# A change to a kernel

A Trainium2 kernel in raw Bass. Each change is traced through the code before it is run; then its result is given, and at the end why.

## The inputs

From the reference program:

~~~python
kernel_name = 'mk_lm_tower_d2_tok_ids512_r4_8be05c'
~~~

The reference program's inputs, by name, type and shape:

~~~text
x: int32 [4, 512]
L0_tok_W_emb: float32 [128, 50257]
L0_tok_W_pos: float32 [512, 128]
L0_attn_edge_index: int32 [2, 8192]
L0_attn_edge_attr: float32 [8192, 3]
L0_attn_q_w: float32 [128, 128]
L0_attn_q_b: float32 [128]
L0_attn_k_w: float32 [128, 128]
L0_attn_k_b: float32 [128]
L0_attn_v_w: float32 [128, 128]
L0_attn_v_b: float32 [128]
L0_attn_o_w: float32 [128, 128]
L0_attn_o_b: float32 [128]
L0_attn_eb_w: float32 [8, 3]
L0_attn_eb_b: float32 [8]
L0_ffn_Wg: float32 [128, 16]
L0_ffn_bg: float32 [16]
L0_ffn_We: float32 [16, 128, 128]
L0_ffn_be: float32 [16, 128]
L1_attn_W_in: float32 [128, 512]
L1_attn_conv_w: float32 [256, 4]
L1_attn_conv_b: float32 [256]
L1_attn_W_xproj: float32 [256, 40]
L1_attn_W_dt: float32 [8, 256]
L1_attn_b_dt: float32 [256]
L1_attn_A_log: float32 [256, 16]
L1_attn_D: float32 [256]
L1_attn_W_out: float32 [256, 128]
L1_attn_gamma: float32 [128]
L1_attn_beta: float32 [128]
L1_ffn_gate_w: float32 [128, 16]
L1_ffn_w1: float32 [16, 128, 512]
L1_ffn_b1: float32 [16, 512]
L1_ffn_w2: float32 [16, 512, 128]
L1_ffn_b2: float32 [16, 128]
L1_ffn_sw1: float32 [128, 512]
L1_ffn_sb1: float32 [512]
L1_ffn_sw2: float32 [512, 128]
L1_ffn_sb2: float32 [128]
~~~

## The kernel

This version passes the check below. Parts that the changes do not touch are left out, as marked.

~~~python
from contextlib import ExitStack
import numpy as np
import concourse.bass as bass
from concourse import mybir
F32 = mybir.dt.float32
BF16 = mybir.dt.bfloat16
F16 = mybir.dt.float16
I32 = mybir.dt.int32
U32 = mybir.dt.uint32
ACT = mybir.ActivationFunctionType
ALU = mybir.AluOpType
AX = mybir.AxisListType
P = 128
B, N, D = 4, 512, 128
T = B * N
NT = T // P
TB = N // P
H, HD = 8, 16
G = 4
NG = H // G
EDGES = 8192
EPS = 1e-5
EXPERTS0 = 16
DI, DS, DR, DC = 256, 16, 8, 4
NH = DI // P
E1, HID = 16, 512
CAP = T // E1
HC = HID // P
FAR = 1024.0
Q_PART = (0, 0, 0, 1, 1, 2)
K_PART = (0, 1, 2, 0, 1, 0)
NTERM = len(Q_PART)
Q_RUNS = ((0, 3, 0, 0), (3, 2, 1, 0), (5, 1, 2, 0))
K_RUNS = ((0, 3, 0, 1), (3, 2, 0, 1), (5, 1, 0, 0))
STACK_LOADS = len(Q_RUNS) + len(K_RUNS)
ROW_CB = NTERM * HD
ROW_MAX = ROW_CB + 3
ROWS_A, ROWS_B = ROW_MAX, ROW_MAX + 3
UNITS = B * H
QKV_BANK = (0, 3, 2, 5)
LAG = 7
SPAN = 1024
NSPAN = T // SPAN
SU = 4
ROUTE = D + E1
BITS = 30
STEPS = BITS // 2
LAST_NORMS = [("own", 0), ("own", 1), ("own", 2), ("next", 0), ("own", 3), ("next", 1), ("next", 2), ("next", 3)]
AHEAD = 5
A1, B1 = 16, 8
def slots():
# ... lines 52 to 55 left out
        def score(t, u=u, now=now):
            if u < UNITS:
                now.append(("score", u, t))
        def when(first, step, kind, count, v=v, now=now):
            if v >= first and (v - first) % step == 0 and (v - first) // step < count:
                now.append((kind, (v - first) // step, 0))
        score(0)
        if 0 <= v - G < UNITS:
            now.append(("pv", (v - G) // G, (v - G) % G))
        score(1)
        if u % G == 0 and 0 < u <= UNITS:
            now.append(("turn_max", u // G - 1, 0))
        if 0 <= v < UNITS:
            now.append(("prob", v, 0))
        score(2)
        if 0 <= v < UNITS:
            now.append(("prob", v, 1))
        score(3)
        if u < 2:
            now.append(("qkv", u + 2, 0))
        if 2 <= u < 4:
            now.append(("parts", u, 0))
        when(2 * G, G, "turn_out", UNITS // G)
        when(H + G + 2, H, "turn_back", B)
        when(H + G + 3, H, "project", B)
        when(H + G + 4, H, "normalise", B)
        when(H + G + 6, H, "norm", B)
        out.append(now)
    last = [["gate 0"], [], [], [], ["pick 0"], [], [],
            ["select 0", "select 1", "update 0", "update 1"],
            ["renorm 0", "expand 0", "renorm 1"], [], [],
            ["conv 0 0", "gate 1", "expand 1", "conv 0 1", "smooth 0", "pick 1", "conv 1 0", "select 2", "select 3",
             "update 2", "update 3", "reduce 0", "renorm 2", "renorm 3", "relu 0", "conv 1 1", "expand 2", "smooth 1",
             "expand 3", "conv 2 0", "reduce 1", "conv 2 1", "smooth 2", "relu 1", "conv 3 0", "reduce 2",
             "conv 3 1", "smooth 3", "relu 2"]]
    for now, more in zip(out[UNITS + LAG - 1:], last):
        for piece in more:
            kind, k, *half = piece.split()
            now.append((kind, int(k), int(half[0]) if half else 0))
    return out
SLOTS = slots()
X_BANK = (7, 7, 6, 7)
DT_BANK = (6, 5, 6, 0, 4, 5, 6, 7)
BANK_USES = ("turn_max", "turn_out", "turn_back", "project", "norm")
NORMED = {piece: k for k, piece in enumerate((p for now in SLOTS for p in now if p[0] in ("normalise", "renorm")),
                                             B + 1)}
BANK_USE = {piece: k for k, piece in enumerate(p for now in SLOTS for p in now if p[0] in BANK_USES)}
def tower_kernel(nc, ids, emb, pos, edges, wanted, absent, attrs, ebw, ident, identb, ones,
                 wq, wk, wv, wo, qb, kb, vb, ob,
                 lane, wg0, bg0, we0, be0,
                 w_in, conv_w, conv_b, w_x, c_pick, w_dt, b_dt, a_log, d_skip, w_out, gamma, beta,
                 gate_w, w1, b1, w2, b2, sw1, sb1, sw2, sb2,
                 same_expert, bit_values, before, onesb, run_start, a_iota, b_iota, tile_of, own_expert, own_a,
                 out):
    ctx = ExitStack()
    with ctx:
        def sb(name, shape, dt=F32, stack=ctx):
            return stack.enter_context(nc.sbuf_tensor(name, shape, dt))
        def sem(name):
            return ctx.enter_context(nc.semaphore(name))
        def dram(name, shape, dt=F32):
            return nc.dram_tensor(name, shape, dt, kind="Internal").ap()
        h = sb("h", [P, NT, D])
        xn = sb("xn", [P, NT, D])
        xT = sb("xT", [P, T])
        stats = sb("stats", [P, NT, 6])
        mv = sb("mv", [P, NT, 2])
        rstd = sb("rstd", [P, NT])
# ... lines 124 to 139 left out
        bdt_sb = sb("bdt_sb", [P, NH])
        a_sb = sb("a_sb", [P, NH, DS])
        ds_sb = sb("ds_sb", [P, NH])
        wout_sb = sb("wout_sb", [P, NH, D])
        gamma_sb = sb("gamma_sb", [P, D])
        beta_sb = sb("beta_sb", [P, D])
        ps = ctx.enter_context(nc.psum_tensor("ps", [P, 8, 512], F32))
# ... lines 147 to 201 left out
        sz = sb("sz", [P, NH, T], F32, mam)
        xc = sb("xc", [P, NH, T], F32, mam)
        dt = sb("dt", [P, NH, T], F32, mam)
        dtx = sb("dtx", [P, NH, T], F32, mam)
        dbl_mem = sb("dbl_mem", [P, 2, SPAN], F32, mam)
        dbl = dbl_mem[0:32].rearrange("p k n -> p (k n)")
        c_stack = sb("c_stack", [P, T], BF16, mam)
        c_mid = sb("c_mid", [P, B, N], BF16, mam)
        a_neg = sb("a_neg", [P, NH, DS], F32, mam)
        d_diag = sb("d_diag", [P, NH, P], F32, mam)
        decay = sb("decay", [P, 4, SPAN], F32, mam)
        drive = sb("drive", [P, 4, SPAN], F32, mam)
        state = sb("state", [P, 2, SPAN], F32, mam)
        read_out = sb("read_out", [P, 4, SPAN], F32, mam)
        conv = [a.rearrange("p k (j n) -> p k j n", n=N) for a in (read_out[:, 0:2], state[:])]
        b_mem = sb("b_mem", [P, 2, SPAN], F32, mam)
        b_row = (b_mem[:, 0, :], b_mem[:, 1, :], dbl_mem[:, 0, :], dbl_mem[:, 1, :])
        mam.close()
# ... lines 220 to 310 left out
        pads_set, xz_full, xi_done, z_done = sem("pads_set"), sem("xz_full"), sem("xi_done"), sem("z_done")
        conv_done, xc_done = sem("conv_done"), sem("xc_done")
        beta_added = sem("beta_added")
        c_rest_done, c_mid_done = sem("c_rest_done"), sem("c_mid_done")
        late_mid_done, late_c_done = sem("late_mid_done"), sem("late_c_done")
        dbl_full, dbl_done, c_cast, c_done = (
            sem(n) for n in ("dbl_full", "dbl_done", "c_cast", "c_done"))
        b_out = sem("b_out")
        dt_full, dt_abs, dt_relu, dt_log, dt_done, dtx_done = (
            sem(n) for n in ("dt_full", "dt_abs", "dt_relu", "dt_log", "dt_done", "dtx_done"))
        diag_done, edge_zero = sem("diag_done"), sem("edge_zero")
        row_b_in = [sem(f"row_b_in{j}") for j in range(SU)]
# ... lines 323 to 345 left out
        def tile_cols(i):
            return slice(i * P, (i + 1) * P)
# ... lines 348 to 361 left out
        def _(sp):
# ... lines 363 to 393 left out
            for g in range(UNITS // G):
# ... lines 395 to 398 left out
                if g == 1:
                    for dst, src in ((win_sb, w_in), (cw_sb, conv_w), (cvb_sb, conv_b), (wx_sb, w_x),
                                     (pick_sb, c_pick), (wdt_sb, w_dt), (bdt_sb, b_dt), (a_sb, a_log),
                                     (ds_sb, d_skip), (wout_sb, w_out), (gamma_sb, gamma), (beta_sb, beta)):
                        sp.dma_start(dst[:], src).then_inc(mamba_in, 16)
            def row_of(q, i, j):
                sp.wait_ge(drive_full, i * (NH * SU) + (q * NH * DS + NH * (j + 1)))
                sp.dma_start(b_row[j],
                             b_d[bass.ds(i * SU + j, 1), q * SPAN:(q + 1) * SPAN].partition_broadcast(P)
                             ).then_inc(row_b_in[j], 16)
            for b in range(B):
# ... lines 410 to 442 left out
        def _(pool):
# ... lines 444 to 447 left out
            def gather_tokens(b):
                for i in range(b * TB, (b + 1) * TB):
                    pool.indirect_dma_start(h[:, i, :], None, emb,
                                            bass.IndirectOffsetOnAxis(ids_sb[:, i:i + 1], 0)).then_inc(emb_in[b], 16)
# ... lines 452 to 502 left out
            for b in range(2):
                cols, rest, mid = slice(b * N, (b + 1) * N), c_rest[:, b, :], c_mid[:, b, :]
                pool.wait_ge(c_rest_done, b + 1)
                if not b:
                    pool.wait_ge(beta_added, 1)
# ... lines 508 to 515 left out
            for q in range(NSPAN):
# ... lines 517 to 523 left out
                with pool.Fori(0, DS // SU) as i:
                    for j in range(SU):
                        pool.wait_ge(row_b_in[j], i * 16 + (q * DS // SU + 1) * 16)
                        for half in range(NH):
                            n = NH * j + half
                            pool.wait_ge(dtx_done, NH * q + half + 1)
                            pool.wait_ge(scanned, i * (NH * SU) + (q * NH * DS + n + 1))
                            nc.gpsimd.tensor_tensor(drive[:, n % 4, :], dtx[:, half, q * SPAN:(q + 1) * SPAN],
                                                    b_row[j], ALU.mult).then_inc(drive_full, 1)
            for norm, b in LAST_NORMS:
# ... lines 534 to 544 left out
            def gather_rows(e):
                if e % B1 == 0:
                    pool.wait_ge(idx_done, e // B1 + 1)
                if e >= AHEAD:
                    pool.wait_ge(rows_turned, e - AHEAD + 1)
                pool.indirect_dma_start(rows[:, e, :], None, route_d,
                                        bass.IndirectOffsetOnAxis(idx_t[:, e:e + 1], 0)).then_inc(rows_in[e % AHEAD], 16)
            def add_rows(e):
                k = e // 2
                pool.wait_ge(routed_done, e + 1)
                if k:
                    pool.wait_ge(added[e % 2], 16 * k)
                elif e:
                    pool.wait_ge(zeroed, 17)
                else:
                    pool.wait_ge(base_out, 16)
                pool.indirect_dma_start((out, odd_d)[e % 2], bass.IndirectOffsetOnAxis(idx_t[:, e:e + 1], 0),
                                        routed[:, e, :], None, compute_op=ALU.add).then_inc(added[e % 2], 16)
# ... lines 563 to 571 left out
        def _(act):
            steps = [0]
            def link(ins):
                steps[0] += 1
                ins.then_inc(act_step, 1)
                act.wait_ge(act_step, steps[0])
            act.wait_ge(proj_in, 128)
            link(nc.scalar.mul(qb4[:], qb_sb[:], 1.0 / HD ** 0.5))
            def xT_copy(b):
                act.wait_ge(turned, b + 1)
                nc.scalar.copy(xT[:, b * N:(b + 1) * N], ps[:, 6 + b % 2, :]).then_inc(xT_done, 1)
            def qk_parts(b):
                act.wait_ge(qkv_full, b + 1)
                if b >= 2:
                    act.wait_ge(parts_done, b - 1)
                nc.scalar.activation(qk[:, b % 2, 0, :], ps[:, QKV_BANK[b], :], ACT.Identity, bias=qb4[:],
                                     scale=1.0 / HD ** 0.5)
                link(nc.scalar.activation(qk[:, b % 2, 1, :], ps[:, QKV_BANK[b] + 1, :], ACT.Identity,
                                          bias=kb_sb[:]))
                if b >= 2:
                    act.wait_ge(parts_out[b - 2], 16)
                nc.scalar.copy(qk_part[:, b % 2, :, 0, :], qk[:, b % 2]).then_inc(part_cast, 1)
                act.wait_ge(part_rest, b + 1)
                nc.scalar.copy(qk_part[:, b % 2, :, 1, :], qk_rest[:]).then_inc(part_cast, 1)
            xT_copy(0)
            xT_copy(1)
            qk_parts(0)
            qk_parts(1)
            xT_copy(2)
            xT_copy(3)
            act.wait_ge(cb_turned, 1)
            nc.scalar.copy(cb_row[:], ps[0:3 * H * TB, 7, 0:P // 2].bitcast(BF16)).then_inc(cb_rows, 1)
            def silus(b):
                act.wait_ge(xz_full, 2 * b + 1)
                for half in range(NH):
                    ins = nc.scalar.copy(xi[:, half, b, DC - 1:], ps[:, 2 + half, :])
                ins.then_inc(xi_done, 1)
                act.wait_ge(xz_full, 2 * b + 2)
                for half in range(NH):
                    ins = nc.scalar.activation(sz[:, half, b * N:(b + 1) * N], ps[:, 2 + NH + half, :], ACT.Silu)
                ins.then_inc(z_done, 1)
            def conv_silu(b):
                for half in range(NH):
                    act.wait_ge(conv_done, NH * b + half + 1)
                    nc.scalar.activation(xc[:, half, b * N:(b + 1) * N], conv[b % 2][:, half, 1, :], ACT.Silu,
                                         bias=cvb_sb[:, half:half + 1]).then_inc(xc_done, 1)
            def projected(b):
                act.wait_ge(dbl_full, b + 1)
                nc.scalar.copy(dbl[:, b * N:(b + 1) * N], ps[0:32, X_BANK[b], :]).then_inc(dbl_done, 1)
                nc.scalar.copy(c_stack[:, b * N:(b + 1) * N], ps[:, X_BANK[b], :]).then_inc(c_cast, 1)
            def dt_abs_of(b):
                for half in range(NH):
                    k = NH * b + half
                    act.wait_ge(dt_full, k + 1)
                    nc.scalar.activation(dt[:, half, b * N:(b + 1) * N], ps[:, DT_BANK[k], :], ACT.Abs,
                                         bias=bdt_sb[:, half:half + 1]).then_inc(dt_abs, 1)
            for now in SLOTS:
                for piece in now:
                    kind, k, j = piece
                    if kind in ("turn_max", "turn_back", "norm"):
                        act.wait_ge(bank_full, BANK_USE[piece] + 1)
                    if kind == "qkv":
                        qk_parts(k)
                    if kind == "turn_max":
                        if k >= 2:
                            act.wait_ge(max_in[k % 2], 16 * (k // 2))
                        nc.scalar.copy(nmax_row[:, k % 2, :],
                                       ps[0:3 * G * TB, 7, 0:P // 2].bitcast(BF16)).then_inc(bank_read, 1)
                    if kind == "prob":
                        g, hh = k // G, k % G
                        if hh == 0 and j == 0 and g >= 2:
                            act.wait_ge(pv_full, g - 1)
                        act.wait_ge(expo_full, 2 * k + j + 1)
                        nc.scalar.activation(probs[:, g % 2, hh, 2 * j:2 * j + 2, :],
                                             ps[:, 2 + 2 * j:4 + 2 * j, :], ACT.Exp).then_inc(expo_read, 1)
                    if kind == "pv" and j == G - 1:
                        act.wait_ge(pv_full, k + 1)
                        nc.scalar.copy(oT[:, k % 2, :], ps[:, 6, :]).then_inc(pv_read, 1)
                    if kind == "turn_back":
                        nc.scalar.copy(onT[:], ps[:, 7, :]).then_inc(bank_read, 1)
                    if kind == "norm":
                        nc.scalar.activation(xT[:, k * N:(k + 1) * N], ps[:, 7, :], ACT.Copy,
                                             accum_out=pooled[:, k:k + 1]).then_inc(bank_read, 1)
                    if kind == "gate":
                        act.wait_ge(gate_full, 2 * k + 2)
                        nc.scalar.activation(small[:, 32:48], small[:, 16:32], ACT.Exp, bias=small[:, 80:81],
                                             accum_out=small[:, 81:82]).then_inc(gate_exp, 1)
                    if kind == "renorm":
                        act.wait_ge(turned3, k + 1)
                        nc.scalar.copy(xT[:, k * N:(k + 1) * N], ps[:, k % 2, :]).then_inc(xT3_done, 1)
                    if kind == "expand":
                        silus(k)
                    if kind == "smooth":
                        conv_silu(k)
                    if kind == "reduce":
                        projected(k)
                        dt_abs_of(k)
            def log_of(q):
                act.wait_ge(dt_abs, NH * 2 * (q + 1))
                for half in range(NH):
                    d_ = dt[:, half, q * SPAN:(q + 1) * SPAN]
                    ins = nc.scalar.activation(d_, d_, ACT.Exp, scale=-1.0)
                if q == 0:
                    link(nc.scalar.activation(a_neg[:], a_sb[:], ACT.Exp))
                    link(nc.scalar.mul(a_neg[:], a_neg[:], -1.0))
                else:
                    link(ins)
                for half in range(NH):
                    d_ = dt[:, half, q * SPAN:(q + 1) * SPAN]
                    nc.scalar.activation(d_, d_, ACT.Ln, bias=1.0).then_inc(dt_log, 1)
            def decay_of(q, i, n):
                j, half = n // NH, n % NH
                act.wait_ge(dt_done, NH * q + half + 1)
                act.wait_ge(scanned, i * (NH * SU) + (q * NH * DS + n + 1))
                nc.scalar.activation(
                    decay[:, n % 4, :].rearrange("p (b n) -> p b n", n=N)[:, :, 1:],
                    dt[:, half, q * SPAN:(q + 1) * SPAN].rearrange("p (b n) -> p b n", n=N)[:, :, 1:],
                    ACT.Exp, scale=a_neg[:, half, bass.ds(i * SU + j, 1)]).then_inc(decay_full, 1)
            log_of(0)
            projected(3)
            act.wait_ge(edge_zero, 1)
            dt_abs_of(3)
            for n in range(NH * SU):
                decay_of(0, 0, n)
            log_of(1)
            for b in range(2, B):
                act.wait_ge(c_rest_done, b + 1)
                nc.scalar.copy(c_stack[64:96, b * N:(b + 1) * N], c_rest[64:96, b, :]).then_inc(late_mid_done, 1)
                nc.scalar.copy(c_mid[96:128, b, :], c_rest[96:128, b, :]).then_inc(late_mid_done, 1)
            with act.Fori(1, DS // SU) as i:
                for n in range(NH * SU):
                    decay_of(0, i, n)
            act.wait_ge(late_c_done, B - 2)
            for dst, src in ((gw_sb, gate_w), (same_sb, same_expert), (bits_sb, bit_values),
                             (before_sb, before), (onesb_sb, onesb), (start_sb, run_start), (ai_sb, a_iota),
                             (bi_sb, b_iota), (tile_sb, tile_of), (own_sb, own_expert), (own_a_sb, own_a), (sw1_sb, sw1),
                             (sw2_sb, sw2), (sb1_sb, sb1), (sb2_sb, sb2), (b1_sb, b1), (b2_sb, b2)):
                act.dma_start(dst[:], src).then_inc(moe_in, 16)
            with act.Fori(0, DS // SU) as i:
                for n in range(NH * SU):
                    decay_of(1, i, n)
            def xT_of(b):
                act.wait_ge(turned4, b + 1)
                nc.scalar.copy(xT[:, b * N:(b + 1) * N], ps[:, b, :]).then_inc(xT4_done, 1)
            for k, (norm, b) in enumerate(LAST_NORMS):
                if norm == "next" and b:
                    xT_of(b - 1)
                act.wait_ge(ln_shift, k + 1)
                for i in range(b * TB, (b + 1) * TB):
                    ins = nc.scalar.activation(xn[:, i, :], (xn if norm == "own" else h)[:, i, :], ACT.Identity,
                                               bias=shift[:, i:i + 1], scale=rstd[:, i:i + 1])
                ins.then_inc(ln_done, 1)
            xT_of(B - 1)
            act.wait_ge(shifted, 1)
            nc.scalar.activation(prob[:], logit[:], ACT.Exp).then_inc(exped, 1)
            act.sem_inc(shid_done, HC)
            act.wait_ge(moe_in, 16 * 17)
            act.sem_inc(shared_done, 1)
            with act.Fori(0, B) as i:
                for c in range(HC):
                    act.wait_ge(shid_full, i * HC + (c + 1))
                    act.wait_ge(sy_full, i + 1)
                    nc.scalar.activation(shid[:, c, :], ps[:, c, :], ACT.Gelu_apprx_tanh,
                                         bias=sb1_sb[:, c:c + 1]).then_inc(shid_done, 1)
                act.wait_ge(sy_full, i + 2)
                nc.scalar.activation(shared[:, bass.ds(i * N, N)], ps[:, 7, :], ACT.Copy).then_inc(shared_done, 1)
            act.wait_ge(hot_done, 1)
            nc.scalar.activation(val_b[:].rearrange("p e i k b -> p (e i) k b")[:, :, 0, :], hot_b[:], ACT.Copy,
                                 scale=lane_sb[:]).then_inc(val_done, 1)
            def rows_turn(e):
                act.wait_ge(rows_turned, e + 1)
                if e >= 2:
                    act.wait_ge(eh_full, e - 1)
                nc.scalar.copy(rowsT[:, e % 2, :], ps[:, 4 * (e % 2), 0:P]).then_inc(rowsT_done, 1)
# ... lines 746 to 755 left out
        def _(dve):
            steps = [0]
            norms = [0]
            def link(ins):
                steps[0] += 1
                ins.then_inc(dve_step, 1)
                dve.wait_ge(dve_step, steps[0])
            def norm_stats(b, src):
                for i in range(b * TB, (b + 1) * TB):
                    ins = nc.vector.bn_stats(stats[:, i, :], src[:, i, :])
                link(ins)
                for i in range(b * TB, (b + 1) * TB):
                    ins = nc.vector.bn_aggr(mv[:, i, :], stats[:, i, :])
                ins.then_inc(ln_mv, 1)
            def normalise(b, src):
                norms[0] += 1
                dve.wait_ge(ln_rstd, norms[0])
                for i in range(b * TB, (b + 1) * TB):
                    ins = nc.vector.tensor_scalar(xn[:, i, :], src[:, i, :], mv[:, i, 0:1], rstd[:, i:i + 1],
                                                  ALU.subtract, ALU.mult)
                ins.then_inc(ln_done, 1)
# ... lines 777 to 785 left out
            def embed(b):
                dve.wait_ge(emb_in[b], 16 * TB)
                link(nc.vector.tensor_tensor(h[:, b * TB:(b + 1) * TB, :], h[:, b * TB:(b + 1) * TB, :],
                                             pos_sb[:], ALU.add))
                norm_stats(b, h)
# ... lines 791 to 851 left out
            def pick(g):
                dve.wait_ge(gate_rows, g + 1)
                dve.wait_ge(lane_in, 16)
                link(nc.vector.tensor_copy(pick_b[:, g, :], ps[:, 6 * g, 32:36]))
                nc.vector.tensor_scalar(off_w[:, 2 * g:2 * g + 2], pick_b[:, g, 0:2], float(D), lane_sb[:], ALU.mult,
                                        ALU.add)
                nc.vector.tensor_copy(off_b[:, 2 * g:2 * g + 2], pick_b[:, g, 0:2]).then_inc(gate_off, 1)
            def gate_of(b):
                return pick_b[:, b // 2, 2 + b % 2:3 + b % 2]
            def update(b):
                hb = h[:, b * TB:(b + 1) * TB, :]
                dve.wait_ge(bias_in[b], 16)
                link(nc.vector.tensor_scalar(b_sel[:, 1, b, :], b_sel[:, 0, b, :], gate_of(b), None, ALU.mult))
                link(nc.vector.tensor_tensor(hb, hb, b_sel[:, 1, b:b + 1, :].to_broadcast([P, TB, D]), ALU.add))
                dve.wait_ge(y0_full, b + 1)
                link(nc.vector.tensor_tensor(hb, hb, ps[:, b % 2, :].rearrange("p (t d) -> p t d", t=TB), ALU.add))
                norm_stats(b, h)
            def convolve(b, halves):
                dve.wait_ge(xi_done, b + 1)
                for half in halves:
                    if b >= 2:
                        dve.wait_ge(xc_done, NH * (b - 2) + half + 1)
                    c0, c1 = conv[b % 2][:, half, 0, :], conv[b % 2][:, half, 1, :]
                    link(nc.vector.tensor_scalar(c0, xi[:, half, b, 0:N], cw_sb[:, half, 0:1], None, ALU.mult))
                    link(nc.vector.scalar_tensor_tensor(c1, xi[:, half, b, 1:1 + N], cw_sb[:, half, 1:2], c0,
                                                        ALU.mult, ALU.add))
                    link(nc.vector.scalar_tensor_tensor(c0, xi[:, half, b, 2:2 + N], cw_sb[:, half, 2:3], c1,
                                                        ALU.mult, ALU.add))
                    nc.vector.scalar_tensor_tensor(c1, xi[:, half, b, 3:3 + N], cw_sb[:, half, 3:4], c0,
                                                   ALU.mult, ALU.add).then_inc(conv_done, 1)
            def c_left_over(b):
                cols = slice(b * N, (b + 1) * N)
                dve.wait_ge(c_cast, b + 1)
                nc.vector.tensor_tensor(c_rest[:, b, :], ps[:, X_BANK[b], :], c_stack[:, cols],
                                        ALU.subtract).then_inc(c_rest_done, 1)
            def dt_relu_of(b):
                for half in range(NH):
                    k = NH * b + half
                    dve.wait_ge(dt_abs, k + 1)
                    nc.vector.tensor_scalar(dtx[:, half, b * N:(b + 1) * N], ps[:, DT_BANK[k], :],
                                            bdt_sb[:, half:half + 1], 0.0, ALU.add, ALU.max).then_inc(dt_relu, 1)
            for now in SLOTS:
                for piece in now:
                    kind, k, j = piece
                    if kind == "parts":
                        qkv_parts(k)
                    if kind == "score":
                        g, hh, n = k // G, k % G, TB * k + j
                        dve.wait_ge(scores_full, n + 1)
                        nc.vector.tensor_reduce(nmax[:, g % 2, hh * TB + j:hh * TB + j + 1], ps[:, n % 2, :],
                                                AX.X, ALU.max, negate=True).then_inc(scores_read, 1)
                        if hh == G - 1 and j == TB - 1:
                            dve.wait_ge(scores_read, TB * (k + 1))
                            m = nmax[:, g % 2]
                            link(nc.vector.tensor_copy(nmax_part[:, g % 2, 0], m))
                            link(nc.vector.tensor_tensor(nmax_rest[:], m, nmax_part[:, g % 2, 0], ALU.subtract))
                            link(nc.vector.tensor_copy(nmax_part[:, g % 2, 1], nmax_rest[:]))
                            nc.vector.tensor_tensor(nmax_part[:, g % 2, 2], nmax_rest[:], nmax_part[:, g % 2, 1],
                                                    ALU.subtract).then_inc(max_parts, 1)
                            dve.wait_ge(max_parts, g + 1)
                    if kind in ("turn_out", "project"):
                        dve.wait_ge(bank_full, BANK_USE[piece] + 1)
                    if kind == "turn_out":
                        g = k % NG
                        o = ps[:, 7, :].rearrange("p (t g e) -> p t g e", t=TB, g=G)
                        link(nc.vector.reciprocal(r_den[:], o[:, :, :, HD]))
                        nc.vector.tensor_tensor(
                            o_nat[:, :, g * G:(g + 1) * G, :], o[:, :, :, 0:HD],
                            r_den[:].rearrange("p t (g o) -> p t g o", o=1).to_broadcast([P, TB, G, HD]),
                            ALU.mult).then_inc(bank_read, 1)
                    if kind == "project":
                        hb = h[:, k * TB:(k + 1) * TB, :]
                        nc.vector.tensor_tensor(hb, hb, ps[:, 7, :].rearrange("p (t d) -> p t d", t=TB),
                                                ALU.add).then_inc(bank_read, 1)
                        dve.wait_ge(bank_read, BANK_USE[piece] + 1)
                        norm_stats(k, h)
                    if kind in ("normalise", "renorm"):
                        normalise(k, h)
                    if kind == "gate":
                        gate(k)
                    if kind == "pick":
                        pick(k)
                    if kind == "select":
                        dve.wait_ge(emb_in[k], 16 * (TB + 1))
                        nc.vector.tensor_scalar(w_sel[:, 1, k, :], w_sel[:, 0, k, :], gate_of(k), None,
                                                ALU.mult).then_inc(sel_done, 1)
                    if kind == "update":
                        update(k)
                    if kind == "conv":
                        if k == j == 0:
                            dve.wait_ge(mamba_in, 16 * 12)
                            dve.wait_ge(pads_set, 1)
                            for half in range(NH):
                                ins = nc.vector.tensor_scalar(d_diag[:, half, :], id_f[:], ds_sb[:, half:half + 1],
                                                              None, ALU.mult)
                            ins.then_inc(diag_done, 1)
                        convolve(k, (j,))
                    if kind == "relu":
                        c_left_over(k)
                        dt_relu_of(k)
            def dt_of(q, half):
                dve.wait_ge(dt_relu, NH * 2 * q + NH + half + 1)
                dve.wait_ge(xc_done, NH * 2 * q + NH + half + 1)
                dve.wait_ge(dt_log, NH * q + half + 1)
                d_, x_ = dt[:, half, q * SPAN:(q + 1) * SPAN], dtx[:, half, q * SPAN:(q + 1) * SPAN]
                nc.vector.tensor_tensor(d_, d_, x_, ALU.add).then_inc(dt_done, 1)
                dve.wait_ge(dt_done, NH * q + half + 1)
                nc.vector.tensor_tensor(x_, d_, xc[:, half, q * SPAN:(q + 1) * SPAN], ALU.mult).then_inc(dtx_done, 1)
            dve.sem_inc(scanned, 4)
            dve.sem_inc(read_full, NH)
            dt_of(0, 0)
            dt_of(0, 1)
            c_left_over(3)
            dt_relu_of(3)
            for q in range(NSPAN):
                with dve.Fori(0, DS // SU) as i:
                    for j in range(SU):
                        for half in range(NH):
                            n = NH * j + half
                            unit = q * NH * DS + n
                            dve.wait_ge(decay_full, i * (NH * SU) + (unit + 1))
                            dve.wait_ge(drive_full, i * (NH * SU) + (unit + 1 + NH * SU))
                            dve.wait_ge(read_full, i * (NH * SU) + (unit + 1))
                            nc.vector.tensor_tensor_scan(state[:, half, :], decay[:, n % 4, :], drive[:, n % 4, :],
                                                         0.0, ALU.mult, ALU.add).then_inc(scanned, 1)
                        dve.wait_ge(c_full, i * SU + (q * (DS + 1) + j + 1))
                        for half in range(NH):
                            unit = q * NH * DS + NH * j + half
                            dve.wait_ge(scanned, i * (NH * SU) + (unit + 5))
                            dve.wait_ge(y_added, i * (NH * SU) + (unit + 1))
                            nc.vector.tensor_tensor(read_out[:, (NH * j + half) % 4, :].rearrange("p (b n) -> p b n", n=N),
                                                    state[:, half, :].rearrange("p (b n) -> p b n", n=N),
                                                    ps[:, 4 + 2 * (j % 2):6 + 2 * (j % 2), :], ALU.mult
                                                    ).then_inc(read_full, 1)
                if q == 0:
                    dt_of(1, 0)
                dve.wait_ge(y_full, q + 1)
                for half in range(NH):
                    s_ = sz[:, half, q * SPAN:(q + 1) * SPAN].rearrange("p (b n) -> p b n", n=N)
                    nc.vector.tensor_tensor(s_, ps[:, 2 * half:2 * half + 2, :], s_, ALU.mult).then_inc(y_done, 1)
                if q == 0:
                    dt_of(1, 1)
            for norm, b in LAST_NORMS:
                xb, hb = xn[:, b * TB:(b + 1) * TB, :], h[:, b * TB:(b + 1) * TB, :]
                if norm == "own":
                    dve.wait_ge(out1_full, b + 1)
                    nc.vector.tensor_tensor(xb, xb, ps[:, 4 + b, :].rearrange("p (t d) -> p t d", t=TB),
                                            ALU.add).then_inc(out1_read, 1)
                    dve.wait_ge(out1_read, b + 1)
                    norm_stats(b, xn)
                else:
                    dve.wait_ge(ln_done, 3 * B + LAST_NORMS.index(("own", b)) + 1)
                    link(nc.vector.tensor_tensor(xb, xb, gamma_sb[:].rearrange("p (o d) -> p o d", o=1)
# ... lines 1005 to 1011 left out
            def over_e(a):
                return a.rearrange("p (i o) -> p i o", o=1).to_broadcast([P, NT, E1])
# ... lines 1014 to 1025 left out
                def bits(step, k0, k1):
                    return bits_sb[:, bass.ds(i * 4 + step, 1), k0:k1].rearrange("p o k -> p (o k)")
# ... lines 1028 to 1052 left out
            def over_i(a):
                return a.rearrange("p (e o) -> p e o", o=1).to_broadcast([P, E1, NT])
            def flat(a):
                return a.rearrange("p e i -> p (e i)")
            link(nc.vector.tensor_tensor(over[:], pe_t, over_i(thr_n[:]), ALU.is_gt))
            link(nc.vector.tensor_tensor(even[:], pe_t, over_i(thr_n[:]), ALU.is_equal))
            def runs(mask, k):
                link(nc.vector.tensor_tensor_scan(flat(run[:, k]), start_sb[:], flat(mask), 0.0, ALU.mult, ALU.add))
# ... lines 1061 to 1110 left out
            def expert_bias(e):
                dve.wait_ge(eh_full, e + 1)
                if e >= 2:
                    dve.wait_ge(eh_done, e - 1)
                nc.vector.tensor_tensor(pre[:, e % 2], ps[:, 1 + e % 2, :].rearrange("p (c n) -> p c n", c=HC),
                                        b1_sb[:, e, :].rearrange("p (c o) -> p c o", o=1).to_broadcast([P, HC, P]),
                                        ALU.add).then_inc(pre_done, 1)
# ... lines 1118 to 1125 left out
        def _(pe):
            mm, tr = nc.tensor.matmul, nc.tensor.transpose
            pe.wait_ge(const_in, 32)
            def turn(b):
                pe.wait_ge(ln_done, b + 1)
                if b >= 2:
                    pe.wait_ge(xT_done, b - 1)
                for i in range(TB):
                    ins = tr(ps[:, 6 + b % 2, tile_cols(i)], xn[:, b * TB + i, :], id_f[:])
                ins.then_inc(turned, 1)
# ... lines 1136 to 1164 left out
            pe.wait_ge(part_cast, 1)
            def project_x(b):
                pe.wait_ge(xc_done, NH * (b + 1))
                for half in range(NH):
                    ins = mm(ps[:, X_BANK[b], :], wx_sb[:, half, :], xc[:, half, b * N:(b + 1) * N],
                             start=(half == 0), stop=(half == NH - 1))
                ins.then_inc(dbl_full, 1)
            def project_dt(b):
                pe.wait_ge(dbl_done, b + 1)
                for half in range(NH):
                    k = NH * b + half
                    if DT_BANK[k] == X_BANK[b]:
                        pe.wait_ge(c_cast, b + 1)
                        pe.wait_ge(c_rest_done, b + 1)
                    mm(ps[:, DT_BANK[k], :], wdt_sb[:, tile_cols(half)], dbl[0:DR, b * N:(b + 1) * N],
                       start=True, stop=True).then_inc(dt_full, 1)
            for now in SLOTS:
                for piece in now:
# ... lines 1183 to 1214 left out
                    if kind == "pv":
                        b, g = k // NG, k % NG
                        pe.wait_ge(expo_read, 2 * G * (k + 1) - (1 if j < 2 else 0))
                        if k and j == 0:
                            pe.wait_ge(pv_read, k)
# ... lines 1220 to 1255 left out
                        pe.wait_ge(sel_done, k + 1)
                        if k >= 2:
                            pe.wait_ge(xT3_done, k - 1)
                        for t in range(TB):
                            ins = mm(ps[:, k % 2, tile_cols(t)], xT[:, k * N + t * P:k * N + (t + 1) * P],
                                     w_sel[:, 1, k, :], start=True, stop=True)
                        ins.then_inc(y0_full, 1)
                    if kind == "renorm":
                        pe.wait_ge(ln_done, NORMED[piece])
                        for t in range(TB):
                            ins = tr(ps[:, k % 2, tile_cols(t)], xn[:, k * TB + t, :], id_f[:])
                        ins.then_inc(turned3, 1)
                    if kind == "expand":
                        pe.wait_ge(xT3_done, k + 1)
                        if k == 0:
                            pe.wait_ge(mamba_in, 16 * 12)
                            pe.wait_ge(expo_read, 2 * UNITS)
                        for n in range(4):
                            if k:
                                pe.wait_ge(xi_done if n < 2 else z_done, k)
                            if k == 2 and n == 3:
                                pe.wait_ge(dt_abs, NH)
                                pe.wait_ge(dt_relu, NH)
                            ins = mm(ps[:, 2 + n, :], win_sb[:, tile_cols(n)], xT[:, k * N:(k + 1) * N], start=True,
                                     stop=True)
                            if n % 2:
                                ins.then_inc(xz_full, 1)
                    if kind == "reduce":
                        if k == 0:
                            pe.wait_ge(bank_read, len(BANK_USE))
                            pe.wait_ge(gate_off, 2)
                            pe.wait_ge(z_done, 2)
                        else:
                            pe.wait_ge(dt_abs, NH * k)
                            pe.wait_ge(dt_relu, NH * k)
                        if k == 1:
                            pe.wait_ge(xT3_done, B)
                        if k == 2:
                            pe.wait_ge(z_done, B)
                        project_x(k)
                        project_dt(k)
            pe.wait_ge(dt_abs, NH * 3 - NH)
            pe.wait_ge(dt_relu, NH * 3 - NH)
            project_x(3)
            pe.wait_ge(c_rest_done, 3)
            project_dt(3)
            pe.wait_ge(diag_done, 1)
            pe.sem_inc(y_added, 4)
            def spread_c(q, state, bank):
                for b in range(2):
                    ins = mm(ps[:, bank + b, :], pick_sb[:, state, :].rearrange("p o m -> p (o m)"),
                             c_stack[:, q * SPAN + b * N:q * SPAN + (b + 1) * N], start=True, stop=True)
                ins.then_inc(c_full, 1)
            def start_y(q):
                for half in range(NH):
                    if q:
                        pe.wait_ge(y_done, NH * (q - 1) + half + 1)
                    for b in range(2):
                        mm(ps[:, 2 * half + b, :], d_diag[:, half, :],
                           xc[:, half, q * SPAN + b * N:q * SPAN + (b + 1) * N], start=True, stop=True)
            for q in range(NSPAN):
                if q == 0:
                    start_y(0)
                    pe.wait_ge(c_done, 4)
                    pe.wait_ge(dt_abs, NH * B)
                    pe.wait_ge(dt_relu, NH * B)
                    pe.wait_ge(read_full, NH)
                    spread_c(0, slice(0, 1), 4)
                else:
                    pe.wait_ge(read_full, NH * q * DS)
                    pe.wait_ge(late_c_done, B - 2)
                    pe.wait_ge(late_mid_done, 2 * (B - 2))
                    spread_c(q, slice(0, 1), 4)
                    start_y(q)
                with pe.Fori(0, DS // SU) as i:
                    for j in range(SU):
                        pe.wait_ge(read_full, i * (NH * SU) + NH * (q * DS + j + 1))
                        spread_c(q, bass.ds(i * SU + (j + 1), 1), 4 + 2 * ((j + 1) % 2))
                        for half in range(NH):
# ... lines 1335 to 1372 left out
            def sum_and_shared(i, step, search=True, last=False):
# ... lines 1374 to 1379 left out
                for k in range(2 * (step % 2), 2 * (step % 2) + 2):
                    if step < 2:
                        pe.wait_ge(shid_done, i * HC + (k + 1))
                        mm(ps[:, k, :], sw1_sb[:, tile_cols(k)], xT[:, bass.ds(i * N, N)], start=True,
                           stop=True).then_inc(shid_full, 1)
                    else:
                        if k == 0:
                            pe.wait_ge(shid_done, i * HC + 2 * HC)
# ... lines 1388 to 1424 left out
            def expert_in(e):
                pe.wait_ge(rows_in[e % AHEAD], 16 * (e // AHEAD + 1))
                if e >= 2:
                    pe.wait_ge(rowsT_done, e - 1)
                tr(ps[:, 4 * (e % 2), 0:P], rows[:, e, 0:D], id_f[:]).then_inc(rows_turned, 1)
            def expert_hidden(e):
                pe.wait_ge(rowsT_done, e + 1)
                if e >= 2:
                    pe.wait_ge(pre_done, e - 1)
                for c in range(HC):
                    ins = mm(ps[:, 1 + e % 2, tile_cols(c)], w1_sb[:, e, tile_cols(c)], rowsT[:, e % 2, :],
                             start=True, stop=True)
                ins.then_inc(eh_full, 1)
            def expert_out(e):
                pe.wait_ge(eh_done, e + 1)
                if e >= 2:
                    pe.wait_ge(routed_done, e - 1)
                o = ps[:, 3 + 2 * (e % 2), 0:P]
                mm(o, ones_f[0:1, :], b2_sb[:, e, :], start=True, stop=False)
                for c in range(HC):
                    ins = mm(o, hid[:, e % 2, c, :], w2_sb[:, e, c, :], start=False, stop=(c == HC - 1))
                ins.then_inc(ey_full, 1)
# ... lines 1447 to 1455 left out
def _layout(x, L0_tok_W_emb, L0_tok_W_pos, L0_attn_edge_index, L0_attn_edge_attr, L0_attn_q_w, L0_attn_q_b,
# ... lines 1457 to 1464 left out
    wanted[:, 0:TB] = np.arange(P)[:, None] + P * np.arange(TB)
    bf16 = mybir.dt.np(BF16)
    def halves(a):
        return c(a.reshape((NH, P) + a.shape[1:]).swapaxes(0, 1))
# ... lines 1469 to 1514 left out
def kernel(**inputs):
    import concourse.bacc as bacc
    from concourse.bass_utils import run_bass_kernel_spmd
    arrays = _layout(**{k: np.asarray(v) for k, v in inputs.items()})
    nc = bacc.Bacc("TRN2", target_bir_lowering=False, num_devices=1)
    args = [nc.dram_tensor(name, a.shape, mybir.dt.from_np(a.dtype), kind="ExternalInput").ap()
            for name, a in arrays.items()]
    out = nc.dram_tensor("out", (T, D), F32, kind="ExternalOutput").ap()
    tower_kernel(nc, **dict(zip(arrays, args)), out=out)
    r = run_bass_kernel_spmd(nc, [arrays], core_ids=[0])
    return r.results[0]["out"].reshape(B, N, D)
~~~

## The check

Each version is built for the chip and then run in the instruction-level simulator with its race detector on. The run must end, and the outputs must be finite and agree with the reference within bounds. A version can fail by a data race, a semaphore race, a deadlock, NaN or inf, wrong values, a read of memory that it has not written, or a refusal by the build. The simulator fills memory that was never written with NaN and refuses most reads of bytes that still belong to an earlier tile.

## Change 1, to the kernel above

~~~diff
--- before.py
+++ after.py
@@ -87,7 +87,7 @@
             ["conv 0 0", "gate 1", "expand 1", "conv 0 1", "smooth 0", "pick 1", "conv 1 0", "select 2", "select 3",
              "update 2", "update 3", "reduce 0", "renorm 2", "renorm 3", "relu 0", "conv 1 1", "expand 2", "smooth 1",
              "expand 3", "conv 2 0", "reduce 1", "conv 2 1", "smooth 2", "relu 1", "conv 3 0", "reduce 2",
-             "conv 3 1", "smooth 3", "relu 2"]]
+             "conv 3 1", "smooth 3", "relu 2", "reduce 3", "log 0", "dtx 0", "relu 3"]]
     for now, more in zip(out[UNITS + LAG - 1:], last):
         for piece in more:
             kind, k, *half = piece.split()
@@ -625,6 +625,19 @@
                     act.wait_ge(dt_full, k + 1)
                     nc.scalar.activation(dt[:, half, b * N:(b + 1) * N], ps[:, DT_BANK[k], :], ACT.Abs,
                                          bias=bdt_sb[:, half:half + 1]).then_inc(dt_abs, 1)
+            def log_of(q):
+                act.wait_ge(dt_abs, NH * 2 * (q + 1))
+                for half in range(NH):
+                    d_ = dt[:, half, q * SPAN:(q + 1) * SPAN]
+                    ins = nc.scalar.activation(d_, d_, ACT.Exp, scale=-1.0)
+                if q == 0:
+                    link(nc.scalar.activation(a_neg[:], a_sb[:], ACT.Exp))
+                    link(nc.scalar.mul(a_neg[:], a_neg[:], -1.0))
+                else:
+                    link(ins)
+                for half in range(NH):
+                    d_ = dt[:, half, q * SPAN:(q + 1) * SPAN]
+                    nc.scalar.activation(d_, d_, ACT.Ln, bias=1.0).then_inc(dt_log, 1)
             for now in SLOTS:
                 for piece in now:
                     kind, k, j = piece
@@ -666,19 +679,8 @@
                     if kind == "reduce":
                         projected(k)
                         dt_abs_of(k)
-            def log_of(q):
-                act.wait_ge(dt_abs, NH * 2 * (q + 1))
-                for half in range(NH):
-                    d_ = dt[:, half, q * SPAN:(q + 1) * SPAN]
-                    ins = nc.scalar.activation(d_, d_, ACT.Exp, scale=-1.0)
-                if q == 0:
-                    link(nc.scalar.activation(a_neg[:], a_sb[:], ACT.Exp))
-                    link(nc.scalar.mul(a_neg[:], a_neg[:], -1.0))
-                else:
-                    link(ins)
-                for half in range(NH):
-                    d_ = dt[:, half, q * SPAN:(q + 1) * SPAN]
-                    nc.scalar.activation(d_, d_, ACT.Ln, bias=1.0).then_inc(dt_log, 1)
+                    if kind == "log":
+                        log_of(0)
             def decay_of(q, i, n):
                 j, half = n // NH, n % NH
                 act.wait_ge(dt_done, NH * q + half + 1)
@@ -687,10 +689,7 @@
                     decay[:, n % 4, :].rearrange("p (b n) -> p b n", n=N)[:, :, 1:],
                     dt[:, half, q * SPAN:(q + 1) * SPAN].rearrange("p (b n) -> p b n", n=N)[:, :, 1:],
                     ACT.Exp, scale=a_neg[:, half, bass.ds(i * SU + j, 1)]).then_inc(decay_full, 1)
-            log_of(0)
-            projected(3)
             act.wait_ge(edge_zero, 1)
-            dt_abs_of(3)
             for n in range(NH * SU):
                 decay_of(0, 0, n)
             log_of(1)
@@ -890,6 +889,14 @@
                     dve.wait_ge(dt_abs, k + 1)
                     nc.vector.tensor_scalar(dtx[:, half, b * N:(b + 1) * N], ps[:, DT_BANK[k], :],
                                             bdt_sb[:, half:half + 1], 0.0, ALU.add, ALU.max).then_inc(dt_relu, 1)
+            def dt_of(q, half):
+                dve.wait_ge(dt_relu, NH * 2 * q + NH + half + 1)
+                dve.wait_ge(xc_done, NH * 2 * q + NH + half + 1)
+                dve.wait_ge(dt_log, NH * q + half + 1)
+                d_, x_ = dt[:, half, q * SPAN:(q + 1) * SPAN], dtx[:, half, q * SPAN:(q + 1) * SPAN]
+                nc.vector.tensor_tensor(d_, d_, x_, ALU.add).then_inc(dt_done, 1)
+                dve.wait_ge(dt_done, NH * q + half + 1)
+                nc.vector.tensor_tensor(x_, d_, xc[:, half, q * SPAN:(q + 1) * SPAN], ALU.mult).then_inc(dtx_done, 1)
             for now in SLOTS:
                 for piece in now:
                     kind, k, j = piece
@@ -946,23 +953,15 @@
                                                               None, ALU.mult)
                             ins.then_inc(diag_done, 1)
                         convolve(k, (j,))
+                    if kind == "dtx":
+                        dt_of(0, 0)
+                        dt_of(0, 1)
                     if kind == "relu":
                         c_left_over(k)
                         dt_relu_of(k)
-            def dt_of(q, half):
-                dve.wait_ge(dt_relu, NH * 2 * q + NH + half + 1)
-                dve.wait_ge(xc_done, NH * 2 * q + NH + half + 1)
-                dve.wait_ge(dt_log, NH * q + half + 1)
-                d_, x_ = dt[:, half, q * SPAN:(q + 1) * SPAN], dtx[:, half, q * SPAN:(q + 1) * SPAN]
-                nc.vector.tensor_tensor(d_, d_, x_, ALU.add).then_inc(dt_done, 1)
-                dve.wait_ge(dt_done, NH * q + half + 1)
-                nc.vector.tensor_tensor(x_, d_, xc[:, half, q * SPAN:(q + 1) * SPAN], ALU.mult).then_inc(dtx_done, 1)
+            dve.wait_ge(dt_relu, NH * B)
             dve.sem_inc(scanned, 4)
             dve.sem_inc(read_full, NH)
-            dt_of(0, 0)
-            dt_of(0, 1)
-            c_left_over(3)
-            dt_relu_of(3)
             for q in range(NSPAN):
                 with dve.Fori(0, DS // SU) as i:
                     for j in range(SU):
@@ -1286,19 +1285,16 @@
                             pe.wait_ge(gate_off, 2)
                             pe.wait_ge(z_done, 2)
                         else:
-                            pe.wait_ge(dt_abs, NH * k)
-                            pe.wait_ge(dt_relu, NH * k)
+                            pe.wait_ge(dt_abs, NH * min(k, 2))
+                            pe.wait_ge(dt_relu, NH * min(k, 2))
                         if k == 1:
                             pe.wait_ge(xT3_done, B)
                         if k == 2:
                             pe.wait_ge(z_done, B)
                         project_x(k)
+                        if k == 3:
+                            pe.wait_ge(c_rest_done, 3)
                         project_dt(k)
-            pe.wait_ge(dt_abs, NH * 3 - NH)
-            pe.wait_ge(dt_relu, NH * 3 - NH)
-            project_x(3)
-            pe.wait_ge(c_rest_done, 3)
-            project_dt(3)
             pe.wait_ge(diag_done, 1)
             pe.sem_inc(y_added, 4)
             def spread_c(q, state, bank):
~~~

### Trace

1. The hunks, in the diff's order.
 - Slot list: the last entry of `last` gains `"reduce 3", "log 0", "dtx 0", "relu 3"` after `"relu 2"`.
 - ACT: `log_of` moves above the `SLOTS` loop (`dt`, `a_neg`; semaphores `dt_abs`, `act_step`, `dt_log`). A branch `if kind == "log": log_of(0)` is added.
 - ACT tail: `log_of(0)`, `projected(3)`, `dt_abs_of(3)` go, and `edge_zero` stays ahead of `decay_of`.
 - DVE: `dt_of` moves up. A branch `dtx` runs `dt_of(0, 0)` and `dt_of(0, 1)` (`dt`, `dtx`, `xc`; `dt_log`, `dt_done`, `dtx_done`).
 - DVE tail: those two calls and `c_left_over(3)`, `dt_relu_of(3)` go, and `dve.wait_ge(dt_relu, NH * B)` is added before the `sem_inc`s.
 - PE: the waits in `reduce` become `NH * min(k, 2)`. `c_rest_done` >= 3 is awaited between `project_x(3)` and `project_dt(3)`, and the tail block goes (banks 6 and 7).

2. Slot list parsing. `kind, k, *half = piece.split()` gives `("reduce", 3, 0)`, `("log", 0, 0)`, `("dtx", 0, 0)`, `("relu", 3, 0)`. `BANK_USE` selects only kinds in `BANK_USES`, and `NORMED` only `normalise` and `renorm`, so neither numbering shifts. ACT, DVE, PE and Pool each walk the same list and act on their own kinds, in list order. Every printed ACT, DVE and PE branch tests by equality or membership. Part of `slots` is left out, but the `last` list is printed whole.

3. Order on each engine at the tail of the list.
 - ACT: `reduce 2` = `projected(2)`, `dt_abs_of(2)`; `smooth 3` = `conv_silu(3)`; `reduce 3` = `projected(3)`, `dt_abs_of(3)`; then `log 0` = `log_of(0)`.
 - DVE: `conv 3 1`; `relu 2` = `c_left_over(2)`, `dt_relu_of(2)`; `dtx 0`; `relu 3` = `c_left_over(3)`, `dt_relu_of(3)`.
 - PE: `reduce 2`, `reduce 3`, then `diag_done`.
 Before the change ACT ran `log_of(0)` ahead of `projected(3)` and `dt_abs_of(3)`. Now it runs after both. That reversal needs testing against every wait that links the three engines.

4. PE `reduce` counts. For k = 1, `NH * min(1, 2)` = 2, as before. For k = 2 it is 4, as before. For k = 3 it is 4, equal to the removed `NH * 3 - NH` = 4. Does `project_x(3)` overwrite bank 7 (`X_BANK[3]` = 7) while batch 1 is still read there? Batch 1's readers are `projected(1)` on ACT, `c_left_over(1)` on DVE. ACT's `dt_abs` 4 follows `projected(1)`, and DVE's `dt_relu` 4 follows `c_left_over(1)`. The Trainium skill's PSUM page calls the ScalarE and VectorE queues strict FIFO, and both waits are the same values as before. No new hazard comes from this hunk.

5. `project_x(3)` itself. It waits `xc_done` >= `NH * 4` = 8, raised by `conv_silu(3)` in `smooth 3`, ahead of `reduce 3` on ACT. `conv_silu(3)` needs `conv_done` 7 and 8, from `conv 3 0` and `conv 3 1`, both ahead of `dtx 0` on DVE. So `dbl_full` reaches 4.

6. The added `c_rest_done` >= 3. It is met by `c_left_over(2)` in `relu 2`. That needs `c_cast` 3 from `projected(2)`, which precedes `smooth 3` on ACT. `relu 2` precedes `dtx 0`. This wait is met, so bank 6, which held `X_BANK[2]` = 6, is free for `DT_BANK[6]` = 6.

7. `project_dt(3)`, by hand. It waits `dbl_done` >= 4; ACT's `projected(3)` waits only `dbl_full` >= 4 and raises `dbl_done` to 4 and `c_cast` to 4.
 - half 0, k = 6: `DT_BANK[6]` = 6, `X_BANK[3]` = 7, so the inner waits do not apply; `dt_full` becomes 7.
 - half 1, k = 7: `DT_BANK[7]` = 7 equals `X_BANK[3]` = 7, so `pe.wait_ge(c_cast, 4)` and `pe.wait_ge(c_rest_done, b + 1)`, that is `c_rest_done` >= 4.
 For b = 0, banks 6, 5 against 7; for b = 1, banks 6, 0 against 7; for b = 2, banks 4, 5 against 6. Only k = 7 takes this wait.

8. Who raises `c_rest_done` to 4? The printed increment is in `c_left_over`, one per call: `relu 0`, `relu 1`, `relu 2` give 3, and `relu 3` gives the fourth. On DVE `relu 3` stands behind `dtx 0`. `dt_of(0, 0)` waits `dt_relu` >= 2 + 0 + 1 = 3 (met by `relu 1`), `xc_done` >= 3 (met), and `dt_log` >= 1.

9. Who raises `dt_log` to 1? The Ln loop of `log_of(0)`, on ACT, behind `reduce 3`. Within `reduce 3`, `dt_abs_of(3)` does half 0 with `act.wait_ge(dt_full, 7)`, which is met, then half 1 with `act.wait_ge(dt_full, 8)`.

10. Who raises `dt_full` to 8? Only the matmul for k = 7 in `project_dt(3)`, which sits behind `c_rest_done` >= 4 of step 7. The ring is closed:
 - PE at k = 7: `c_rest_done` 3, needs 4, from DVE `relu 3`.
 - DVE at `dt_of(0, 0)`: `dt_log` 0, needs 1, from ACT `log 0`.
 - ACT at `dt_abs_of(3)`, half 1: `dt_full` 7, needs 8, from PE.

11. Does any other path open it? Could `dt_log` be raised earlier? `log_of(1)` comes still later on ACT, and no other printed line increments it. Could Pool raise `c_rest_done`? Its printed code waits on it (`c_rest_done, b + 1` for b = 0, 1), and ACT waits for 3 and 4 in its late loop, which fits one increment per batch from DVE. In the earlier order ACT ran `log_of(0)` with `dt_abs` 4 already met, so DVE passed `dt_of` and reached `c_left_over(3)`, whose `c_cast` 4 needs only `projected(3)`. That way out is gone.

12. The remaining places. `dve.wait_ge(dt_relu, NH * B)` = 8 would be met by `dt_relu_of(3)`, itself behind the ring. `log_of(0)` reads `dt` columns 0 to 1023 (batches 0 and 1), disjoint from batch 3's columns. `edge_zero` still precedes the first `decay_of`. The moved `link` calls keep their own `act_step` count. Operands and engines are unchanged, so nothing new is illegal for the build. Before the ring, the instructions run in the former order with the same waits, so no earlier race appears.

13. Weighing. The stop is independent of timing: each of the three queues is in order, and each blocking wait needs an instruction behind the next engine's blocking wait. No other fault is met before it. The forecast is a deadlock around `DT_BANK[7] == X_BANK[3]`, with PE on `c_rest_done`, DVE on `dt_log` and ACT on `dt_full`.

Verdict before the run: it deadlocks (chance of passing: 2 in 100).

### Result

The version deadlocked.

~~~text
DeadlockException: Deadlock detected!
simulate(): machine quiescent with 20 timeline(s) still parked — deadlock:
  core 0 I-1096: parked on SemWait { wait: SyncWait { sync_type: semaphore, id: 189, ant_name: Some("dt_full"), wait_mode: sem_ge_imm, wait_value: Some(8), wait_reg: None }, receive_overhead_ns: 8 }
  core 0 I-154: parked on SemWait { wait: SyncWait { sync_type: semaphore, id: 189, ant_name: Some("dt_full"), wait_mode: sem_ge_imm, wait_value: Some(8), wait_reg: None }, receive_overhead_ns: 0 }
  core 0 I-2347: parked on SemWait { wait: SyncWait { sync_type: semaphore, id: 192, ant_name: Some("dt_log"), wait_mode: sem_ge_imm, wait_value: Some(1), wait_reg: None }, receive_overhead_ns: 7 }
[cut]
~~~

## Trying a fix

Steps 7 to 10 found it: `dt_full` 8 is ACT's wait in `dt_abs_of(3)`, parked twice, the second waiter likely in left-out code; `dt_log` 1 is DVE's. PE's `c_rest_done` 4 is cut. Putting `relu 3` ahead of `dtx 0` cures it and keeps ACT's new order.

~~~diff
--- before.py
+++ after.py
@@ -88,5 +88,5 @@
              "update 2", "update 3", "reduce 0", "renorm 2", "renorm 3", "relu 0", "conv 1 1", "expand 2", "smooth 1",
              "expand 3", "conv 2 0", "reduce 1", "conv 2 1", "smooth 2", "relu 1", "conv 3 0", "reduce 2",
-             "conv 3 1", "smooth 3", "relu 2", "reduce 3", "log 0", "dtx 0", "relu 3"]]
+             "conv 3 1", "smooth 3", "relu 2", "reduce 3", "relu 3", "log 0", "dtx 0"]]
     for now, more in zip(out[UNITS + LAG - 1:], last):
         for piece in more:
~~~

`c_left_over(3)` needs only `c_cast` 4 from `projected(3)`, so PE gets `c_rest_done` 4 and raises `dt_full` to 8. ACT finishes `dt_abs_of(3)`, DVE finishes `dt_relu_of(3)`, and `log_of(0)` then feeds `dt_of`. No counts change, and the columns of batch 3 are disjoint from those of `dt_of(0, ...)`. The remaining risk is a left-out wait or a shared buffer that relied on the former order, `edge_zero` included; it looks small. Chance of passing: 90 in 100.

The patched version passed the check.

The run confirms that the patched slot list ends and passes the check; no chip ran it. The patch cures the fault: `relu 3` no longer stands behind `dt_log`, while ACT keeps the order the change gave it. It gives up running `dt_of(0, ...)` on DVE ahead of batch 3's `c_left_over` and `dt_relu_of`. By the printed code, `"log 0"` ahead of `"reduce 3"` would also open the ring. The second waiter on `dt_full` was guessed to lie in left-out code; the messages do not identify it, and the cure does not rest on it.

## Why change 1 failed

The deciding rule is from the code: the semaphore waits form a cycle across three in-order queues. Before the change the lines were protected because the tail ran `log_of(0)` before `projected(3)` and `dt_abs_of(3)`. With the in-order ScalarE and VectorE queues that the Trainium skill's PSUM page states, and MATMULs in program order, a chip would hang too (not run).

The trace in hindsight. The forecast was right. Steps 7 to 10 decided it, with the exact ring and the values 4, 1 and 8.

Step 12 is false at "the instructions run in the former order with the same waits": `projected(3)` and the first half of `dt_abs_of(3)` now precede `log_of(0)` on ACT, as step 3 itself said, and `dve.sem_inc(scanned, 4)` no longer precedes `dt_of(0, 0)`. Its conclusion of no earlier race was therefore not earned, though neither the failing run nor the run of the patched version reported one.

The result settles the doubt of step 11, whether another path raises `dt_log` in time: it does not. Step 2 noted that `slots` is partly left out, but the printed `last` list suffices.

To carry over. When work on in-order engines is reordered, as by moving pieces into a shared slot list, follow each cross-engine wait to its increment under the new order, including waits that apply only where two bank numbers coincide, such as `DT_BANK[k] == X_BANK[b]`.
